# A change to a kernel

A Trainium2 kernel in Tile for eight cores. Each change is traced through the code before it is run; then its result is given, and at the end why.

## The inputs

From the reference program:

~~~python
kernel_name = 'mk_adaln_d1_jaxref_r4_08ee38'
~~~

The reference program's inputs, by name, type and shape, before any split over the cores:

~~~text
L0_attn_x: bfloat16 [4, 1024, 256]
L0_attn_wq: bfloat16 [256, 256]
L0_attn_bq: bfloat16 [256]
L0_attn_wk: bfloat16 [256, 256]
L0_attn_bk: bfloat16 [256]
L0_attn_wv: bfloat16 [256, 256]
L0_attn_bv: bfloat16 [256]
L0_attn_wg: bfloat16 [256, 256]
L0_attn_bg: bfloat16 [256]
L0_attn_wo: bfloat16 [256, 256]
L0_attn_bo: bfloat16 [256]
L0_attn_wd: bfloat16 [16, 256]
L0_attn_bd: bfloat16 [16]
L0_attn_gamma: bfloat16 [256]
L0_attn_beta: bfloat16 [256]
L0_ffn_norm_weight: bfloat16 [256]
L0_ffn_router_w: bfloat16 [8, 256]
L0_ffn_sw1: bfloat16 [256, 1024]
L0_ffn_sb1: bfloat16 [1024]
L0_ffn_sw2: bfloat16 [1024, 256]
L0_ffn_sb2: bfloat16 [256]
L0_ffn_ew1: bfloat16 [8, 256, 1024]
L0_ffn_eb1: bfloat16 [8, 1024]
L0_ffn_ew2: bfloat16 [8, 1024, 256]
L0_ffn_eb2: bfloat16 [8, 256]
L0_c: bfloat16 [4, 256]
L0_wmod: bfloat16 [256, 1536]
~~~

## The kernel

This version passes the check below. Parts that the changes do not touch are left out, as marked.

~~~python
import math
from contextlib import ExitStack, nullcontext
import ml_dtypes
import numpy as np
import concourse.bass as bass
import concourse.tile as tile
from concourse import mybir
from concourse.replica_groups import get_cc_xor_peer_info
from concourse.kernels.custom_comms.mesh import tile_mesh_allgather_device
F32 = mybir.dt.float32
BF = mybir.dt.bfloat16
I32 = mybir.dt.int32
U32 = mybir.dt.uint32
ACTF = mybir.ActivationFunctionType
ALU = mybir.AluOpType
AX = mybir.AxisListType
GROUPS = [list(range(8))]
BATCH = ("core_a", "core_b")
L_MIN = 1e-30
L_MAX = 1e30
ALPHA = 0.95
def input_shard_spec():
    d = {"L0_c": (BATCH, None), "L0_attn_x": (BATCH, None, None)}
    for n in ("wq", "wk", "wv", "wg", "wd"):
        d["L0_attn_" + n] = ("hbm", None)
    for n in ("bq", "bk", "bv", "bg", "bd", "gamma", "beta"):
        d["L0_attn_" + n] = ("hbm",)
    return d
def _tables():
# ... lines 30 to 55 left out
    small2 = np.concatenate([np.tile(np.arange(64.0), (128, 8)), (p[:, None] < p[None, :])], 1).astype(ml_dtypes.bfloat16)
    dlt = (p[:, None] + 128 * np.arange(7)[None, :]).astype(np.float32)
    dpos4 = 4.0 * np.maximum(p[:, None] - p[None, :], 0)
    f32t = np.concatenate(
        [dlt, (128.0 - p)[:, None], kone, np.tile(np.arange(8.0), (128, 1)), dpos4, np.ones((128, 128)) / 16384.0], 1
# ... lines 61 to 64 left out
    def __init__(self, tc, eng):
        self._tc, self._eng, self._last = tc, eng, None
    def __getattr__(self, name):
        fn = getattr(self._eng, name)
        def call(*a, **k):
            if self._last is None:
                self._last = fn(*a, **k)
            else:
                with self._tc.issue_after(self._last.ins):
                    self._last = fn(*a, **k)
            return self._last
        return call
def kernel(tc, ins, outs):
# ... lines 78 to 80 left out
    V, A, G, T = nc.vector, nc.scalar, nc.gpsimd, nc.tensor
# ... lines 82 to 87 left out
    with (
        tc.tile_pool(name="const", bufs=1) as cp,
        tc.tile_pool(name="wts", bufs=1) as wp,
        tc.tile_pool(name="work", bufs=2) as sp,
        tc.tile_pool(name="psS", bufs=2, space=bass.MemoryType.PSUM) as psS,
        tc.tile_pool(name="psO", bufs=2, space=bass.MemoryType.PSUM) as psO,
        tc.tile_pool(name="psG", bufs=2, space=bass.MemoryType.PSUM) as psG,
        ExitStack() as stack,
    ):
        def gen(name, dtype=F32):
            return psG.tile([128, 512 if dtype == F32 else 1024], dtype, name=name, tag="gen")
        def big(name, dtype=F32):
            return psS.tile([128, 1024 if dtype == F32 else 2048], dtype, name=name, tag="S")
        pid = nc.sync.partition_id()
        par = pid & 1
        attn_scope = tc.tile_pool(name="attn", bufs=1)
        ap = attn_scope.__enter__()
        setup = tc.tile_pool(name="setup", bufs=1)
        up = setup.__enter__()
        xf = g_("attn_x")
        xt = up.tile([128, 8, 256], BF, name="xt")
        small = cp.tile([128, small_np.shape[1]], BF, name="small")
        small2 = cp.tile([128, small2_np.shape[1]], BF, name="small2")
        f32t = cp.tile([128, f32_np.shape[1]], F32, name="f32t")
        ropet = ap.tile([128, 2, 1024], BF, name="ropet")
        wl = [up.tile([128, 256], BF, name=f"wl{i}") for i in range(4)]
        wmodA = up.tile([128, 2, 512], BF, name="wmodA")
        wmodB = ap.tile([128, 2, 1024], BF, name="wmodB")
        cT = up.tile([128, 2], BF, name="cT")
        bqk = up.tile([128, 2], BF, name="bqk")
        wdl = up.tile([8, 256], BF, name="wdl")
        brow = ap.tile([128, 2, 128], BF, name="brow")
        bdr = up.tile([128, 8], BF, name="bdr")
        gbr = ap.tile([128, 2, 128], BF, name="gbr")
        def bcast(ap1d, n):
            return ap1d.unsqueeze(0).to_broadcast([n, ap1d.shape[0]])
# ... lines 124 to 145 left out
        xo = cp.tile([128, 4, 256], BF, name="xo")
        nc.sync.dma_start(out=xo[:], in_=xflat[bass.ds(par * 512, 512), :].rearrange("(t p) e -> p t e", p=128))
        wol = cp.tile([128, 2, 2, 128], BF, name="wol")
        wo_v = g_("attn_wo")[:, :].rearrange("(t p) e -> p t e", p=128)
        for gg in range(2):
# ... lines 151 to 153 left out
        rwl = cp.tile([8, 256], BF, name="rwl")
        nc.sync.dma_start(out=rwl[:], in_=g_("ffn_router_w")[:, :])
        b1l = cp.tile([72, 128], BF, name="b1l")
        nc.sync.dma_start(out=b1l[0:64, :], in_=g_("ffn_eb1")[:, :].rearrange("e (j p) -> (e j) p", p=128))
        nc.sync.dma_start(out=b1l[64:72, :], in_=g_("ffn_sb1")[:].rearrange("(j p) -> j p", p=128))
        b2l = cp.tile([9, 256], BF, name="b2l")
        nc.sync.dma_start(out=b2l[0:8, :], in_=g_("ffn_eb2")[:, :])
        nc.sync.dma_start(out=b2l[8:9, :], in_=g_("ffn_sb2")[:].unsqueeze(0))
        nwl = cp.tile([128, 2], BF, name="nwl")
        nc.sync.dma_start(out=nwl[:], in_=g_("ffn_norm_weight")[:].rearrange("(k p) -> p k", p=128))
        nw = cp.tile([128, 2], F32, name="nw")
        bo = cp.tile([128, 256], BF, name="bo")
        nc.sync.dma_start(out=bo[:], in_=bcast(g_("attn_bo")[:], 128))
        w1 = wp.tile([128, 9, 2, 1024], BF, name="w1")
        w2 = wp.tile([128, 9, 8, 256], BF, name="w2")
# ... lines 169 to 173 left out
        ident = small[:, 0:128]
# ... lines 175 to 185 left out
        dummy = cp.tile([128, 512], BF, name="dummy")
        V.memset(dummy[:], 0.5)
        cst = cp.tile([128, 8], F32, name="cst")
        for j, v in enumerate((1e-5, 1e-8, -5.0 * math.log(2.0), 1e-30, 1.0, math.log(ALPHA))):
            V.memset(cst[:, j:j + 1], v)
        EPS5, EPS8, B5LN2, TINY, ONE, LNA = (cst[:, j:j + 1] for j in range(6))
        kTall = ap.tile([128, 8, 1024], BF, name="kTm")
        kTm = [[kTall[:, 4 * g + j, :] for j in range(4)] for g in range(2)]
        qaug = [ap.tile([128, 8, 4, 32], BF, name=f"qaug{g}") for g in range(2)]
        v1 = ap.tile([128, 8, 8, 17], BF, name="v1")
# ... lines 196 to 202 left out
        def rsqrt_act(dst, src, eps, n, scale=1.0, tag="rs"):
            t = sp.tile([128, n], F32, name=tag, tag=tag)
            A.activation(t[:], src, ACTF.Ln, bias=eps, scale=scale)
            A.activation(dst, t[:], ACTF.Exp, scale=-0.5)
        def sigmoid_act(dst, src, n, tag):
            t = sp.tile([128, n], F32, name=tag, tag=tag)
            V.tensor_scalar(t[:], src, -1.0, 40.0, ALU.mult, ALU.min)
            A.activation(t[:], t[:], ACTF.Exp)
            A.activation(t[:], t[:], ACTF.Ln, bias=ONE)
            A.activation(dst, t[:], ACTF.Exp, scale=-1.0)
        WT = [ap.tile([128, 2, 512], BF, name=f"WT{i}") for i in range(2)]
        def make_WT(i):
            for k in range(2):
                pw = gen("pw")
                T.matmul(pw[:], wl[i][:, 128 * k:128 * k + 128], pad, start=True, stop=True)
                A.activation(WT[i][:, k, :], pw[:], ACTF.Copy)
        xh = up.tile([128, 8, 256], BF, name="xh")
        stt = up.tile([128, 8, 6], F32, name="stt")
        mv = up.tile([128, 8, 2], F32, name="mv")
        rstd = up.tile([128, 8], F32, name="rstd")
        hT = ap.tile([128, 2, 1024], BF, name="hT")
        sg = up.tile([128, 2], F32, name="sg")
        def warm(n, pool=None):
            pd_ = psO.tile([128, 512], F32, name="pwarm", tag="og") if pool is None else big("pwarm")
            for _ in range(n):
                T.matmul(pd_[:, 0:512], dummy[:, 0:128], dummy[:], start=True, stop=True)
        warm(11)
        def fill(n, rhs):
            wtile = psO.tile([128, 512], F32, name="pfill", tag="og")
            for _ in range(n):
                T.matmul(wtile[:, 0:256], dummy[:, 0:128], rhs, start=True, stop=True)
        nmr = up.tile([128, 8], F32, name="nmr")
        scT = up.tile([128, 2], BF, name="scT")
        sac = cp.tile([128, 4], F32, name="sac")
        bcol = cp.tile([128, 4, 2], F32, name="bcol")
        scB = ap.tile([128, 2, 128], BF, name="scB")
        QTall = ap.tile([128, 2, 1024], BF, name="QTall")
        QT = [QTall[:, g, :] for g in range(2)]
        QTa = [ap.tile([128, 1024], BF, name=f"QTa{g}") for g in range(2)]
        ksq = [ap.tile([128, 2], F32, name=f"ksq{g}") for g in range(2)]
        def proj_mm(g, i, hf, r, k, pp):
            T.matmul(pp[:], WT[i][:, k, 256 * g + 128 * r:256 * g + 128 * r + 128], hT[:, k, 512 * hf:512 * hf + 512], start=(k == 0), stop=(k == 1))
        def proj_a(g, i, hf, pp):
            t1 = sp.tile([128, 512], BF, name="t1", tag="t1", bufs=3)
            V.scalar_tensor_tensor(t1[:], pp[:], bcol[:, 2 * g, i:i + 1], ropet[:, 0, 512 * hf:512 * hf + 512], ALU.add, ALU.mult)
            return t1
        def proj_b(g, i, hf, pp, t1):
            sl = slice(512 * hf, 512 * hf + 512)
            t2 = sp.tile([128, 512], BF, name="t2", tag="t2", bufs=3)
            V.scalar_tensor_tensor(t2[:], pp[:], bcol[:, 2 * g + 1, i:i + 1], ropet[:, 1, sl], ALU.add, ALU.mult)
            if i == 0:
                V.tensor_tensor(QT[g][:, sl], t1[:], t2[:], ALU.add)
            else:
                k_rows(g, sl, t1, t2)
                junk = sp.tile([128, 512], BF, name="junk", tag="junk", bufs=1)
                V.scalar_tensor_tensor(junk[:], t1[:], 1.0, t1[:], ALU.mult, ALU.mult, accum_out=ksq[g][:, hf:hf + 1])
        def k_rows(g, sl, t1, t2):
            for j in range(4):
                r = slice(32 * j, 32 * j + 32)
                eng = G if j > 0 else V
                eng.tensor_tensor(kTm[g][j][r, sl], t1[r, :], t2[r, :], ALU.add)
        def first_mm(i, hf):
            pb = [big("pp")[:, 0:512], psO.tile([128, 512], F32, name="pp1", tag="og")[:]]
            for r in range(2):
                for k in range(2):
                    T.matmul(pb[r], WT[i][:, k, 128 * r:128 * r + 128], hT[:, k, 512 * hf:512 * hf + 512], start=(k == 0), stop=(k == 1))
            return pb
        def first_t0(i, pb):
            t0 = sp.tile([128, 512], BF, name="t0", tag="t0")
            A.activation(t0[:], pb[0], ACTF.Identity, bias=bcol[:, 0, i:i + 1])
            return t0
        def k_bits(g):
            kb = sp.tile([128, 2, 4], BF, name="kb", tag="kb")
            for hf in range(2):
                V.tensor_scalar(kb[:, hf, :], blk, ksq[g][:, hf:hf + 1], None, ALU.mult)
            return kb
        def first_rope(i, hf, pb, t0, rows=True):
            sl = slice(512 * hf, 512 * hf + 512)
            t1 = sp.tile([128, 512], BF, name="t1", tag="t1", bufs=3)
            t2 = sp.tile([128, 512], BF, name="t2", tag="t2", bufs=3)
            V.scalar_tensor_tensor(t2[:], pb[1], bcol[:, 1, i:i + 1], ropet[:, 1, sl], ALU.add, ALU.mult)
            V.tensor_tensor(t1[:], t0[:], ropet[:, 0, sl], ALU.mult)
            if i == 0:
                V.tensor_tensor(QT[0][:, sl], t1[:], t2[:], ALU.add)
            elif rows:
                k_rows(0, sl, t1, t2)
            return t1, t2
        def first_ksq(hf, t0):
            junk = sp.tile([128, 512], BF, name="junk", tag="junk", bufs=1)
            A.activation(junk[:], t0[:], ACTF.Square, accum_out=ksq[0][:, hf:hf + 1])
        pn2s = [None, None]
        def q_norm_mm(g, q2, kb):
            pn2 = gen("pn2")
            for t in range(8):
                T.matmul(pn2[:, 4 * t:4 * t + 4], q2[:, 128 * t:128 * t + 128], blk, start=(t == 0), stop=True, skip_group_check=True)
            for hf in range(2):
                T.matmul(pn2[:, 32:36], ones_bf, kb[:, hf, :], start=False, stop=(hf == 1), skip_group_check=True)
            return pn2
        def q_norm_fin(g, pn2):
            k2 = sp.tile([128, 4], F32, name="k2", tag="k2")
            V.tensor_copy(k2[:], pn2[:, 32:36])
            pr = sp.tile([128, 8, 4], F32, name="pr", tag="pr")
            V.tensor_tensor(pr[:], pn2[:, 0:32].rearrange("p (t j) -> p t j", j=4), k2[:].unsqueeze(1).to_broadcast([128, 8, 4]), ALU.mult)
            A.activation(pr[:], pr[:], ACTF.Ln, bias=TINY, scale=1.0 / 1024.0)
            A.activation(qaug[g][:, :, :, 16], pr[:], ACTF.Exp, scale=0.5, bias=LNA)
        def q_square(g):
            q2 = sp.tile([128, 1024], BF, name="q2", tag="q2", bufs=1)
            V.tensor_tensor(q2[:], QT[g], QT[g], ALU.mult)
            return q2, k_bits(g)
        def q_shift(g):
            qa = qaug[g]
            pq = gen("pq", BF)
            for t in range(8):
                T.transpose(pq[:, 128 * t:128 * t + 128], qa[:, t, :, :].rearrange("p j c -> p (j c)"), ident)
            for hf in range(2):
                sl = slice(512 * hf, 512 * hf + 512)
                V.tensor_tensor(QTa[g][:, sl], QT[g][:, sl], pq[:, sl], ALU.add)
        hm = up.tile([128, 2], F32, name="hm")
        hmb = up.tile([128, 2, 128], BF, name="hmb")
        z = up.tile([128, 8], F32, name="z")
        pd = up.tile([128, 8], F32, name="pd")
        ld = ap.tile([128, 8], F32, name="ld")
        WvgT = ap.tile([128, 2, 256], BF, name="WvgT")
        wdT = up.tile([128, 2, 8], BF, name="wdT")
        Dh = ap.tile([128, 8, 128], BF, name="Dh")
        def decay_diag(h):
            (V if h == 0 else G).tensor_scalar(Dh[:, h, :], dpos4, ld[:, h:h + 1], None, ALU.mult)
        facl = up.tile([128, 8, 8], F32, name="facl")
        fac = ap.tile([128, 8, 8], F32, name="fac")
        Dq = fac[:, 7, :]
        ld4 = ap.tile([128, 8], F32, name="ld4")
        Vd = ap.tile([128, 28, 8, 17], BF, name="Vd")
        dbase = [0, 7, 13, 18, 22, 25, 27]
        def v_decay(g, d):
            n = 7 - d
            V.tensor_tensor(
                Vd[:, dbase[d]:dbase[d] + n, 4 * g:4 * g + 4, :],
                v1[:, d + 1:8, 4 * g:4 * g + 4, :],
                fac[:, d, 4 * g:4 * g + 4].unsqueeze(2).unsqueeze(1).to_broadcast([128, n, 4, 17]),
                ALU.mult,
            )
        last_mm = [None]
        def scores_of(kx, qx, dx, kt):
            ps = big("ps")
            tail = None
            for hf in range(2):
                diag = kt // 4 == hf
                tail = T.matmul(ps[:, 512 * hf:512 * hf + 512], kx[:, 128 * kt:128 * kt + 128], qx[:, 512 * hf:512 * hf + 512], start=True, stop=not diag, skip_group_check=True)
                if diag:
                    tail = T.matmul(ps[:, 128 * kt:128 * kt + 128], ident, dx, start=False, stop=True, skip_group_check=True)
            last_mm[0] = tail
            return ps
        def scores(h, kt):
            g, j = h // 4, h % 4
            return scores_of(kTm[g][j], QTa[g][:], Dh[:, h, :], kt)
        def aggr(t):
            V.bn_aggr(mv[:, t, :], stt[:, t, :])
        def x_hat(t):
            if t == 1:
                A.activation(xh[:, t, :], xt[:, t, :], ACTF.Identity, scale=rstd[:, t:t + 1], bias=nmr[:, t:t + 1])
            else:
                V.tensor_scalar(xh[:, t, :], xt[:, t, :], mv[:, t, 0:1], rstd[:, t:t + 1], ALU.subtract, ALU.mult)
        def w_mm(i):
            pws = [gen("pw"), gen("pw")]
            for k in range(2):
                T.matmul(pws[k][:], wl[i][:, 128 * k:128 * k + 128], pad, start=True, stop=True)
            return pws
        def w_out(i, k, pws):
            A.activation(WT[i][:, k, :], pws[k][:], ACTF.Copy)
        def flip(hf):
            px = [big("pxa", BF), psO.tile([128, 1024], BF, name="pxb", tag="og")]
            for t in range(4):
                for k in range(2):
                    T.transpose(px[k][:, 128 * t:128 * t + 128], xh[:, 4 * hf + t, 128 * k:128 * k + 128], ident)
            return px
        def h_in(hf, px, k):
            dst, src = hT[:, k, 512 * hf:512 * hf + 512], px[k][:, 0:512]
            if k == 0:
                A.activation(dst, src, ACTF.Identity, scale=sac[:, 2 + k:3 + k], bias=sac[:, k:k + 1])
            else:
                V.tensor_scalar(dst, src, sac[:, 2 + k:3 + k], sac[:, k:k + 1], ALU.mult, ALU.add)
        def v_mm(hf):
            pvv = gen("pvv") if hf == 0 else psO.tile([128, 512], F32, name="pvv1", tag="og")
            T.matmul(pvv[:].rearrange("p (t n) -> p t n", t=4), ones_bf[0:1, :], brow[0:1, 0, :].unsqueeze(1).to_broadcast([1, 4, 128]), start=True, stop=False, skip_group_check=True)
            for t4 in range(4):
                for k in range(2):
                    T.matmul(pvv[:, 128 * t4:128 * t4 + 128], hT[:, k, 512 * hf + 128 * t4:512 * hf + 128 * t4 + 128], WvgT[:, k, 0:128], start=False, stop=(k == 1), skip_group_check=True)
            return pvv
        def v_out(hf, pvv):
            dst, src = v1[:, 4 * hf:4 * hf + 4, :, 0:16], pvv[:].rearrange("p (t h c) -> p t h c", t=4, c=16)
            if hf == 0:
                A.activation(dst, src, ACTF.Copy)
            else:
                V.tensor_copy(dst, src)
        V, A, T = _InOrder(tc, nc.vector), _InOrder(tc, nc.scalar), _InOrder(tc, nc.tensor)
# ... lines 398 to 416 left out
        for ch in range(4):
# ... lines 418 to 464 left out
        q2s = sp.tile([128, 1024], BF, name="q2", tag="q2", bufs=1)
# ... lines 466 to 474 left out
        sgz = sp.tile([128, 8], F32, name="sgz", tag="sgz")
# ... lines 476 to 493 left out
        decay_diag(0)
        V.tensor_tensor(facl[:, 0:7, :], ld[:].unsqueeze(1).to_broadcast([128, 7, 8]), dlt.unsqueeze(2).to_broadcast([128, 7, 8]), ALU.mult)
        V.tensor_scalar(facl[:, 7, :], ld[:], d128, None, ALU.mult)
        V.tensor_scalar(ld4[:], ld[:], 4.0, None, ALU.mult)
# ... lines 498 to 503 left out
        V, A, T = nc.vector, nc.scalar, nc.tensor
        decay_diag(1)
        bc = cp.tile([128, 1024], F32, name="bc")
        gabo = cp.tile([128, 256], F32, name="gabo")
        def mod_rows(ch):
            pr = gen("pmr")
            for k in range(2):
                T.matmul(pr[:], scB[:, k, :], wmodB[:, k, 512 * ch:512 * ch + 512], start=(k == 0), stop=(k == 1))
            V.tensor_copy(bc[:, 512 * ch:512 * ch + 512], pr[:])
        def mod_floor():
            G.tensor_scalar(bc[:, 512:768], bc[:, 512:768], 1.0, None, ALU.add)
            for c0 in (0, 768):
                sgn = sp.tile([128, 256], F32, name="sgn", tag="sgn", bufs=1)
                v = bc[:, c0:c0 + 256]
                G.tensor_scalar(sgn[:], v, 0.0, 2.0, ALU.is_ge, ALU.mult)
                G.tensor_scalar(sgn[:], sgn[:], -1.0, None, ALU.add)
                G.tensor_tensor(v, v, sgn[:], ALU.mult)
                G.tensor_scalar(v, v, 0.25, None, ALU.max)
                G.tensor_tensor(v, v, sgn[:], ALU.mult)
            G.tensor_tensor(gabo[:], bc[:, 0:256], bo[:], ALU.mult)
            G.tensor_tensor(b2l[:], b2l[:], bc[0:9, 768:1024], ALU.mult)
            for q in range(2):
                G.tensor_tensor(w2[:, 8, 4 * q:4 * q + 4, :], w2[:, 8, 4 * q:4 * q + 4, :], bc[:, 768:1024].unsqueeze(1).to_broadcast([128, 4, 256]), ALU.mult)
        setup.__exit__(None, None, None)
        ptp = stack.enter_context(tc.tile_pool(name="pt", bufs=3, reuse_waits="tile"))
        slp = ptp
        krow = ptp.tile([128, 1024], F32, name="krow", bufs=1)
        nc.sync.dma_start(out=krow[:], in_=krow_d[:, :])
        gt = ap.tile([128, 8, 128], BF, name="gt")
        gz = ap.tile([128, 8, 128], BF, name="gz")
        ge = ap.tile([128, 8, 128], F32, name="ge")
        def g_half(hf):
            pg = gen("pgt")
            for t4 in range(4):
                for k in range(2):
                    T.matmul(pg[:, 128 * t4:128 * t4 + 128], hT[:, k, 512 * hf + 128 * t4:512 * hf + 128 * t4 + 128], WvgT[:, k, 128:256], start=(k == 0), stop=(k == 1), skip_group_check=True)
            V.tensor_tensor(gz[:, 4 * hf:4 * hf + 4, :], pg[:].rearrange("p (t c) -> p t c", t=4), brow[:, 1, :].unsqueeze(1).to_broadcast([128, 4, 128]), ALU.add)
            e = ge[:, 4 * hf:4 * hf + 4, :]
            V.tensor_scalar(e, gz[:, 4 * hf:4 * hf + 4, :], -1.0, 40.0, ALU.mult, ALU.min)
        def g_exp():
            A.activation(ge[:], ge[:], ACTF.Exp)
        def g_add():
            V.tensor_scalar(ge[:], ge[:], 1.0, None, ALU.add)
        def g_rec(t):
            V.reciprocal(ge[:, t, :], ge[:, t, :])
        gb = ap.tile([128, 8, 128], BF, name="gb")
        def g_mul():
            V.tensor_tensor(gz[:], gz[:], ge[:], ALU.mult)
        def g_mul2():
            V.tensor_tensor(gt[:], gz[:], gbr[:, 0, :].unsqueeze(1).to_broadcast([128, 8, 128]), ALU.mult)
            V.tensor_tensor(gb[:], gz[:], gbr[:, 1, :].unsqueeze(1).to_broadcast([128, 8, 128]), ALU.mult)
        woT = cp.tile([128, 2, 256], BF, name="woT")
        rwT = cp.tile([128, 2, 8], BF, name="rwT")
        b1c = cp.tile([128, 72], F32, name="b1c")
        xb = cp.tile([128, 4, 256], F32, name="xb")
        def consts_a():
            pwo = gen("pwo", BF)
            for gg in range(2):
                for mo in range(2):
                    T.transpose(pwo[:, 256 * gg + 128 * mo:256 * gg + 128 * mo + 128], wol[:, mo, gg, :], ident)
                T.transpose(pwo[:, 512 + 8 * gg:520 + 8 * gg], rwl[:, 128 * gg:128 * gg + 128], ident[0:8, 0:8])
            for gg in range(2):
                V.tensor_tensor(woT[:, gg, :], pwo[:, 256 * gg:256 * gg + 256], bc[:, 0:256], ALU.mult)
            V.tensor_copy(rwT[:].rearrange("p k n -> p (k n)"), pwo[:, 512:528])
        def consts_b():
            pb1 = gen("pb1", BF)
            T.transpose(pb1[:, 0:72], b1l[:], ident[0:72, 0:72])
            V.tensor_copy(b1c[:], pb1[:, 0:72])
            V.tensor_copy(nw[:], nwl[:])
            for t in range(4):
                G.tensor_tensor(xb[:, t, :], xo[:, t, :], gabo[:], ALU.add)
        pay = ap.tile([128, 8, 128], BF, name="pay")
        rcv = cp.tile([128, 2, 4, 128], BF, name="rcv")
        lG = ap.tile([128, 8, 8], F32, name="lG")
        lS = ap.tile([128, 8], F32, name="lS")
        def expo(ps):
            P = ptp.tile([128, 1024], BF, name="P", tag="P")
            A.activation(P[:], ps[:], ACTF.Exp, scale=0.25)
            return P
        def new_og():
            return psO.tile([128, 2, 8, 17], F32, name="og", tag="og")
        def weigh_of(vpast, vfut, kt, P, og):
            for qt in range(8):
                rhs, f = (vpast(qt), 0) if qt >= kt else (vfut(qt), 1)
                T.matmul(og[:, f, qt, :], P[:, 128 * qt:128 * qt + 128], rhs, start=(kt == 0 and qt == 0), stop=(kt == 7), skip_group_check=True)
        def weigh(h, kt, P, og):
            weigh_of(lambda q: v1[:, kt, h, :], lambda q: Vd[:, dbase[kt - q - 1] + q, h, :], kt, P, og)
        def finish_a(og, Dcol, l_out):
            o = sp.tile([128, 8, 17], F32, name="o", tag="o")
            V.tensor_copy(o[:], og[:, 0, :, :])
            V.scalar_tensor_tensor(o[:, 0:7, :], og[:, 1, 0:7, :], Dcol, o[:, 0:7, :], ALU.mult, ALU.add)
            V.tensor_scalar(l_out, o[:, :, 16], 1e-36, None, ALU.max)
            rl = sp.tile([128, 8], F32, name="rl", tag="rl")
            V.reciprocal(rl[:], l_out)
            on = sp.tile([128, 8, 16], F32, name="on", tag="on", bufs=6)
            sq = sp.tile([128, 8, 16], F32, name="sq", tag="sq")
            s2 = sp.tile([128, 2], F32, name="s2", tag="s2", bufs=3)
            V.scalar_tensor_tensor(on[:], o[:, :, 0:16], 1.0, rl[:].unsqueeze(2).to_broadcast([128, 8, 16]), ALU.mult, ALU.mult, accum_out=s2[:, 0:1])
            V.scalar_tensor_tensor(sq[:], on[:], 1.0, on[:], ALU.mult, ALU.mult, accum_out=s2[:, 1:2])
            return on, s2
        def finish_s(on, s2):
            pg = gen("pg")
            T.matmul(pg[:, 0:2], onesN, s2[:], start=True, stop=True)
            mg = sp.tile([128, 2], F32, name="mg", tag="mg", bufs=6)
            V.tensor_copy(mg[:], pg[:, 0:2])
            vr = sp.tile([128, 1], F32, name="vr", tag="vr", bufs=6)
            V.scalar_tensor_tensor(vr[:], mg[:, 0:1], mg[:, 0:1], mg[:, 1:2], ALU.mult, ALU.subtract)
            V.tensor_scalar(vr[:], vr[:], 0.0, -1.0, ALU.min, ALU.mult)
            return on, mg, vr
        def finish_b(cols, on, mg, vr):
            rg = sp.tile([128, 1], F32, name="rg", tag="rg")
            rsqrt_act(rg[:], vr[:], EPS5, 1, tag="rs2")
            V.scalar_tensor_tensor(on[:], on[:], mg[:, 0:1], gt[:, :, cols], ALU.subtract, ALU.mult)
            V.scalar_tensor_tensor(pay[:, :, cols], on[:], rg[:, 0:1], gb[:, :, cols], ALU.mult, ALU.add)
        def head_cols(h):
            return slice(16 * h, 16 * h + 16)
        def guard():
            lf = lG[:].rearrange("p j t -> p (j t)")
            ok = sp.tile([128, 64], F32, name="ok", tag="ok", bufs=1)
            okc = sp.tile([128, 1], F32, name="okc", tag="okc", bufs=1)
            V.tensor_scalar(ok[:], lf, L_MIN, None, ALU.is_ge)
            V.scalar_tensor_tensor(ok[:], lf, L_MAX, ok[:], ALU.is_le, ALU.mult, accum_out=okc[:])
            badb = sp.tile([128, 1], BF, name="badb", tag="badb", bufs=1)
            V.tensor_scalar(badb[:], okc[:], -1.0, 64.0, ALU.mult, ALU.add)
            pf = gen("pf")
            T.matmul(pf[0:1, 0:1], badb[:], ones_bf[:, 0:1], start=True, stop=True)
            fl = sp.tile([1, 1], I32, name="fl", tag="fl")
            V.tensor_copy(fl[:], pf[0:1, 0:1])
            return fl
        def redo(fl):
            fv = nc.values_load(fl[0:1, 0:1], min_val=0, max_val=8192)
            with tc.If(fv > 0):
                with tc.For_i(0, 8) as hv:
                    kc = slp.tile([128, 1024], BF, name="kc", tag="kc", bufs=1)
                    V.tensor_copy(kc[:], kTall[:, bass.ds(hv, 1), :].rearrange("p o n -> p (o n)"))
                    qc = slp.tile([128, 1024], BF, name="qc", tag="qc", bufs=1)
                    V.tensor_copy(qc[:], QTall[:, bass.ds(hv // 4, 1), :].rearrange("p o n -> p (o n)"))
                    sc1 = sp.tile([128, 2], F32, name="sc1", tag="sc1", bufs=1)
                    V.tensor_copy(sc1[:, 0:1], ld4[:, bass.ds(hv, 1)])
                    V.tensor_copy(sc1[:, 1:2], fac[:, 7, bass.ds(hv, 1)])
                    dc = slp.tile([128, 128], BF, name="dc", tag="dc", bufs=1)
                    V.tensor_copy(dc[:], Dh[:, bass.ds(hv, 1), :].rearrange("p o n -> p (o n)"))
                    vc = slp.tile([128, 8, 17], BF, name="vc", tag="vc", bufs=1)
                    V.tensor_copy(vc[:], v1[:, :, bass.ds(hv, 1), :].rearrange("p t o c -> p t (o c)"))
                    vdc = slp.tile([128, 28, 17], BF, name="vdc", tag="vdc", bufs=1)
                    V.tensor_copy(vdc[:], Vd[:, :, bass.ds(hv, 1), :].rearrange("p t o c -> p t (o c)"))
                    dmx = sp.tile([128, 8], F32, name="dmx", tag="dmx", bufs=1)
                    for qt in range(8):
                        ps = big("ps")
                        for hf in range(2):
                            T.matmul(ps[:, 512 * hf:512 * hf + 512], qc[:, 128 * qt:128 * qt + 128], kc[:, 512 * hf:512 * hf + 512], start=True, stop=True)
                        sc = ge[:].rearrange("p t c -> p (t c)")
                        V.tensor_scalar(sc, krow[:], -128.0 * qt, 0.0, ALU.add, ALU.max)
                        V.scalar_tensor_tensor(sc, sc, sc1[:, 0:1], ps[:], ALU.mult, ALU.add)
                        V.tensor_reduce(dmx[:, qt:qt + 1], sc, AX.X, ALU.max)
                    qa = qaug[0]
                    V.tensor_copy(qa[:, :, :, 16], dmx[:].unsqueeze(2).to_broadcast([128, 8, 4]))
                    pq = gen("pq", BF)
                    for t in range(8):
                        T.transpose(pq[:, 128 * t:128 * t + 128], qa[:, t, :, :].rearrange("p j c -> p (j c)"), ident)
                    qs = slp.tile([128, 1024], BF, name="qs", tag="qs", bufs=1)
                    V.tensor_tensor(qs[:], qc[:], pq[:], ALU.add)
                    og = gen("ogs")[:, 0:272].rearrange("p (f t c) -> p f t c", f=2, c=17)
                    for kt in range(8):
                        P = expo(scores_of(kc[:], qs[:], dc[:], kt))
                        weigh_of(lambda q: vc[:, kt, :], lambda q: vdc[:, dbase[kt - q - 1] + q, :], kt, P, og)
                    finish_b(bass.ds(hv * 16, 16), *finish_s(*finish_a(og, sc1[:, 1:2], lS[:])))
        def exchange():
            with tc.collective(replica_groups=GROUPS, shared_outs=[rcv[:]], sems=1, alternate_barrier_sems=True) as cc:
                (recv,) = cc.sems
                for arm in tc.SwitchCoreId([mybir.EngineType.Pool], n=128):
                    p = arm.logical % 2
                    peer = get_cc_xor_peer_info(arm.logical, 1, node_id_4=arm.node_id_4)
                    cc.remote_dma(rcv[:, 1], pay[:, 4 - 4 * p:8 - 4 * p, :], remote_sem=recv, pid=peer.peer_pid, routing_id=peer.peer_routing_id, dma_engine_mask=peer.peer_dma_mask)
                    cc.remote_dma(rcv[:, 0], pay[:, 4 * p:4 * p + 4, :], remote_sem=recv, pid=arm.pa.pnc, routing_id=arm.pa.rid, dma_engine_mask=peer.peer_dma_mask)
                cc.wait_inc(recv, 32, acquire=[rcv[:]])
        vd = [lambda d=d: v_decay(1, d) for d in range(7)]
        box = {}
        def pj(i, hf):
            def unit(r, k):
                if k == 0:
                    box["pp"] = gen("pp0")
                proj_mm(1, i, hf, r, k, box["pp"])
                if k == 1:
                    if r == 0:
                        box["t1"] = proj_a(1, i, hf, box["pp"])
                    else:
                        proj_b(1, i, hf, box["pp"], box["t1"])
            return [lambda r=r, k=k: unit(r, k) for r in range(2) for k in range(2)]
        def q_sq():
            box["q"] = q_square(1)
        def q_mm():
            q_norm_fin(1, q_norm_mm(1, *box["q"]))
        idle = lambda: None
        def decay_some(lo, hi):
            for h in range(lo, hi):
                decay_diag(h)
        def g_rec2(t):
            g_rec(t)
            g_rec(t + 1)
        bg = [lambda: decay_some(2, 4)]
        heads = [f for i, hf in ((1, 0), (1, 1), (0, 0), (0, 1)) for f in pj(i, hf)]
        for k, f in enumerate(heads):
            bg.append(f)
            if k % 4 == 3:
                bg.append(vd[k // 4])
        bg.append(lambda: (vd[4](), vd[5]()))
        bg += [q_sq, q_mm, vd[6], lambda: q_shift(1)]
        bg += [lambda: decay_some(4, 8), lambda: mod_rows(0), lambda: mod_rows(1), mod_floor, lambda: g_half(0), idle, lambda: g_half(1), g_exp, g_add]
        bg += [lambda t=t: g_rec2(t) for t in range(0, 8, 2)]
        bg += [g_mul, consts_a, idle, g_mul2, consts_b, idle, idle]
        its = [(h, kt) for h in range(8) for kt in range(8)]
        og, fin = None, None
        late = []
        for n, (h, kt) in enumerate(its):
            P = expo(sq_.pop(0))
            if n + 2 < len(its):
                sq_.append(scores(*its[n + 2]))
            if kt == 0:
                og = new_og()
            weigh(h, kt, P, og)
            if kt == 1 and fin is not None:
                mid = finish_a(fin[1], Dq[:, fin[0]:fin[0] + 1], lG[:, fin[0], :])
            elif bg:
                with tc.issue_after(last_mm[0].ins) if n + 2 < len(its) else nullcontext():
                    bg.pop(0)()
            elif late and kt != 0:
                finish_b(*late.pop(0))
            if kt == 3 and fin is not None:
                late.append((head_cols(fin[0]), *finish_s(*mid)))
            if kt == 7:
                fin = (h, og)
        while late:
            finish_b(*late.pop(0))
        r = finish_s(*finish_a(fin[1], Dq[:, 7:8], lG[:, 7, :]))
        fl = guard()
        finish_b(head_cols(7), *r)
# ... lines 741 to 746 left out
        fp = stack.enter_context(tc.tile_pool(name="ffn", bufs=2, reuse_waits="tile"))
        x2 = fp.tile([128, 4, 256], F32, name="x2", bufs=1)
        comb = cp.tile([128, 4, 9], F32, name="comb")
        over = cp.tile([128, 4, 8], F32, name="over")
        V.memset(comb[:, :, 8:9], 1.0)
        gbB = bc[:, 768:1024]
        HC = [dict(), dict()]
        def og1(name, dtype=F32):
            return psO.tile([128, 512 if dtype == F32 else 1024], dtype, name=name, tag="og")
        def pre_a(c):
            pt = gen("pt", BF)
            aT = fp.tile([128, 2, 2, 128], BF, name="aT", tag="aT")
            for tt in range(2):
                for gg in range(2):
                    T.transpose(pt[:, 256 * tt + 128 * gg:256 * tt + 128 * gg + 128], rcv[:, gg, 2 * c + tt, :], ident)
            A.activation(aT[:].rearrange("p t k n -> p (t k n)"), pt[:, 0:512], ACTF.Copy)
            po = og1("po")
            for tt in range(2):
                for gg in range(2):
                    T.matmul(po[:, 256 * tt:256 * tt + 256], aT[:, tt, gg, :], woT[:, gg, :], start=(gg == 0), stop=(gg == 1), skip_group_check=True)
            V.tensor_tensor(x2[:, 2 * c:2 * c + 2, :], po[:].rearrange("p (t n) -> p t n", t=2), xb[:, 2 * c:2 * c + 2, :], ALU.add)
        def pre_b(c):
            D = HC[c]
            mv2 = sp.tile([128, 2, 2], F32, name="mv2", tag="mv2")
            for tt in range(2):
                s6 = sp.tile([128, 6], F32, name="s6", tag="s6")
                V.bn_stats(s6[:], x2[:, 2 * c + tt, :])
                V.bn_aggr(mv2[:, tt, :], s6[:])
            r2 = sp.tile([128, 2], F32, name="r2", tag="r2")
            rsqrt_act(r2[:], mv2[:, :, 1], EPS5, 2, tag="rs3")
            h2 = fp.tile([128, 2, 256], F32, name="h2", tag="h2")
            hs = fp.tile([128, 256], F32, name="hs", tag="hs")
            ss = sp.tile([128, 2], F32, name="ss", tag="ss")
# ... lines 780 to 784 left out
            r3 = sp.tile([128, 2], F32, name="r3", tag="r3")
            rsqrt_act(r3[:], ss[:], EPS8, 2, scale=1.0 / 256.0, tag="rs4")
            nb = fp.tile([128, 2, 256], BF, name="nb", tag="nb")
# ... lines 788 to 792 left out
            nT = fp.tile([128, 2, 256], BF, name="nT", tag="nT")
# ... lines 794 to 797 left out
        def logits(c):
            if not pl_box:
                pl_box.append(og1("pl"))
            nT = HC[c]["nT"]
            for tt in range(2):
                t = 2 * c + tt
                for k in range(2):
                    T.matmul(pl_box[0][:, 8 * t:8 * t + 8], nT[:, k, 128 * tt:128 * tt + 128], rwT[:, k, :], start=(t == 0 and k == 0), stop=(k == 1), skip_group_check=True)
        S = fp.tile([128, 4, 8, 64], BF, name="S", bufs=1)
        combb = fp.tile([128, 4, 9], BF, name="combb", bufs=1)
        def route():
            pr = sp.tile([128, 4, 8], F32, name="prb", tag="prb")
            sigmoid_act(pr[:].rearrange("p t e -> p (t e)"), pl_box[0][:, 0:32], 32, "sgr")
            v8 = sp.tile([128, 4, 8], F32, name="v8", tag="v8")
            ix = sp.tile([128, 4, 8], U32, name="ix", tag="ix")
# ... lines 813 to 816 left out
            ixf = sp.tile([128, 4, 2], F32, name="ixf", tag="ixf")
            V.tensor_copy(ixf[:], ix[:, :, 0:2])
            io = iota8.unsqueeze(1).to_broadcast([128, 4, 8])
            eq = sp.tile([128, 2, 4, 8], F32, name="eq", tag="eq")
            for s in range(2):
                V.tensor_tensor(eq[:, s], io, ixf[:, :, s:s + 1].to_broadcast([128, 4, 8]), ALU.is_equal)
            sel = sp.tile([128, 4, 8], BF, name="sel", tag="sel")
# ... lines 824 to 827 left out
            posm = sp.tile([128, 4, 8], F32, name="posm", tag="posm")
# ... lines 829 to 832 left out
            den = sp.tile([128, 4, 1], F32, name="den", tag="den")
            V.scalar_tensor_tensor(den[:], v8[:, :, 0:1], 1e-6, v8[:, :, 1:2], ALU.add, ALU.add)
            V.reciprocal(den[:], den[:])
            w12 = sp.tile([128, 4, 2], F32, name="w12", tag="w12")
# ... lines 837 to 842 left out
        xg = fp.tile([128, 2, 8, 256], BF, name="xg", bufs=1)
# ... lines 844 to 857 left out
        CT = fp.tile([128, 2, 8, 128], BF, name="CT", bufs=1)
        wsl = fp.tile([128, 2, 8], F32, name="wsl", bufs=1)
        cbT = fp.tile([9, 512], BF, name="cbT", bufs=1)
# ... lines 861 to 882 left out
        def relu(dst, src, b, on_act):
            if on_act:
                A.activation(dst, src, ACTF.Relu, bias=b)
            else:
                V.tensor_scalar(dst, src, b, 0.0, ALU.add, ALU.max)
        def hidden(w1e, b1e, rhs, act=(0, 2, 4, 5, 6)):
            hh = fp.tile([128, 8, 256], BF, name="hh", tag="hh", bufs=4)
            for q in range(2):
                ph = big("ph")
                for j4 in range(4):
                    jj = q * 4 + j4
                    for k in range(2):
                        T.matmul(ph[:, 256 * j4:256 * j4 + 256], w1e[:, k, 128 * jj:128 * jj + 128], rhs(k), start=(k == 0), stop=(k == 1), skip_group_check=True)
                for j4 in range(4):
                    relu(hh[:, q * 4 + j4, :], ph[:, 256 * j4:256 * j4 + 256], b1e[:, q * 4 + j4:q * 4 + j4 + 1], q * 4 + j4 in act)
            return hh
        acc = []
        def shared(c):
            hh = hidden(w1[:, 8, :, :], b1c[:, 64:72], lambda k: HC[c]["nT"][:, k, :], (0, 1, 2, 4, 5, 6) if c == 0 else tuple(range(8)))
            if c == 0:
                acc.extend(gen(f"acc{tt}")[:].rearrange("p (c n) -> p c n", c=2) for tt in range(2))
            for tt in range(2):
                for jj in range(8):
                    T.matmul(acc[tt][:, c, :], hh[:, jj, 128 * tt:128 * tt + 128], w2[:, 8, jj, :], start=(c == 0 and jj == 0), stop=False, skip_group_check=True)
        def bias2():
            for c in range(2):
                for tt in range(2):
                    T.matmul(acc[tt][:, c, :], cbT[:, 256 * c + 128 * tt:256 * c + 128 * tt + 128], b2l[:], start=False, stop=False, skip_group_check=True)
        def hid_e(e):
            return hidden(w1[:, e, :, :], b1c[:, 8 * e:8 * e + 8], lambda k: xg[:, k, e, :])
        def out_half(e, hg, c, py, y, last):
            for jj in range(8):
                T.matmul(py[:, 256 * c:256 * c + 256], hg[:, jj, 128 * c:128 * c + 128], w2[:, e, jj, :], start=(jj == 0 and (c == 0 or last)), stop=(jj == 7), skip_group_check=True)
            V.scalar_tensor_tensor(y[:, c, :], py[:, 256 * c:256 * c + 256], wsl[:, c, e:e + 1], gbB, ALU.mult, ALU.mult)
        def new_y():
            return fp.tile([128, 2, 256], BF, name="y", tag="y", bufs=4)
        def out_e(e, hg):
            py = og1("py")
            y = new_y()
            for c in range(2):
                for jj in range(8):
                    T.matmul(py[:, 256 * c:256 * c + 256], hg[:, jj, 128 * c:128 * c + 128], w2[:, e, jj, :], start=(c == 0 and jj == 0), stop=(jj == 7), skip_group_check=True)
            for c in range(2):
                V.scalar_tensor_tensor(y[:, c, :], py[:, 256 * c:256 * c + 256], wsl[:, c, e:e + 1], gbB, ALU.mult, ALU.mult)
            return y
        def combine_half(e, y, c):
            for tt in range(2):
                r = slice(64 * tt, 64 * tt + 64)
                T.matmul(acc[tt][:, c, :], CT[r, c, e, :], y[r, c, :], start=False, stop=(e == 7), skip_group_check=True)
        def combine(e, y):
            for c in range(2):
                combine_half(e, y, c)
        def overflow_flag():
            ov = sp.tile([128, 1], F32, name="ov", tag="ov")
            ob2 = sp.tile([128, 32], F32, name="ob2", tag="ob2")
            V.tensor_scalar(ob2[:], over[:].rearrange("p t e -> p (t e)"), 0.0, None, ALU.is_gt)
            V.tensor_reduce(ov[:], ob2[:], AX.X, ALU.add)
            ovb = sp.tile([128, 1], BF, name="ovb", tag="ovb")
            V.tensor_copy(ovb[:], ov[:])
            pf = og1("pf2")
            T.matmul(pf[0:1, 0:1], ovb[:], ones_bf[:, 0:1], start=True, stop=True)
            f2 = sp.tile([1, 1], I32, name="f2", tag="f2")
            V.tensor_copy(f2[:], pf[0:1, 0:1])
            return f2
        def overflow(f2):
            fv2 = nc.values_load(f2[0:1, 0:1], min_val=0, max_val=4096)
            with tc.If(fv2 > 0):
                with tc.For_i(0, 8) as ev_:
                    b1x = sp.tile([128, 8], F32, name="b1x", tag="b1x", bufs=1)
                    ovx = sp.tile([128, 4], F32, name="ovx", tag="ovx", bufs=1)
                    V.tensor_copy(b1x[:], b1c[:, bass.ds(ev_ * 8, 8)])
                    V.tensor_copy(ovx[:], over[:, :, bass.ds(ev_, 1)].rearrange("p t o -> p (t o)"))
                    for c in range(2):
                        hh = hidden(w1[:, bass.ds(ev_, 1), :, :].rearrange("p o k n -> p (o k) n"), b1x[:], lambda k: HC[c]["nT"][:, k, :])
                        w2e = w2[:, bass.ds(ev_, 1), :, :].rearrange("p o k n -> p (o k) n")
                        for tt in range(2):
# ... lines 959 to 961 left out
                            tmp = fp.tile([128, 256], F32, name="hs", tag="hs")
# ... lines 963 to 965 left out
        evs = [fp.tile([128, 8, 512], BF, name=f"ev{c}", bufs=1) for c in range(2)]
        for c in range(2):
            G.memset(evs[c][:], 0.0)
        def send_half(cc, c):
            ob = fp.tile([128, 2, 256], BF, name="ob", tag="ob")
# ... lines 971 to 1028 left out
~~~

## The check

Each version is built for the chip and then run in the instruction-level simulator with its race detector on. The run must end, and the outputs must be finite and agree with the reference within bounds. A version can fail by a data race, a semaphore race, a deadlock, NaN or inf, wrong values, a read of memory that it has not written, or a refusal by the build. The simulator fills memory that was never written with NaN and refuses most reads of bytes that still belong to an earlier tile. Tile gives a tile its slot at its first write; tiles of one tag take their slots in the order in which the code first writes them, while other ready work may be reordered; a deadlock over slots is found when the kernel is built. The race detector takes semaphore waits and drains, with what follows from them, as order. Queue order serves between TensorE's matmuls and transposes, except in the row-tile case below; on another engine it does not order a compute instruction's write after an earlier compute instruction's read, whatever the distance. It also counts as data races, when nothing orders them, two engines on one PSUM bank and 32-partition quadrant, reads included; two matmuls from different row tiles of one tiling mode into one bank and quadrant; and two Pool instructions in which different Q7 cores both read or both write the same 16 partitions, the cores being counted from each operand's start partition. A wait on an engine's compute instruction covers its earlier compute instructions. Most reads of SBUF or PSUM bytes last written under another tensor's name are refused, padding included.

## Change 1, to the kernel above

~~~diff
--- before.py
+++ after.py
@@ -505,11 +505,13 @@
         decay_diag(1)
         bc = cp.tile([128, 1024], F32, name="bc")
         gabo = cp.tile([128, 256], F32, name="gabo")
-        def mod_rows(ch):
-            pr = gen("pmr")
-            for k in range(2):
-                T.matmul(pr[:], scB[:, k, :], wmodB[:, k, 512 * ch:512 * ch + 512], start=(k == 0), stop=(k == 1))
-            V.tensor_copy(bc[:, 512 * ch:512 * ch + 512], pr[:])
+        parts = {}
+        def mod_rows(ch, k):
+            if k == 0:
+                parts["m"] = gen("pmr")
+            T.matmul(parts["m"][:], scB[:, k, :], wmodB[:, k, 512 * ch:512 * ch + 512], start=(k == 0), stop=(k == 1))
+            if k == 1:
+                V.tensor_copy(bc[:, 512 * ch:512 * ch + 512], parts["m"][:])
         def mod_floor():
             G.tensor_scalar(bc[:, 512:768], bc[:, 512:768], 1.0, None, ALU.add)
             for c0 in (0, 768):
@@ -532,14 +534,16 @@
         gt = ap.tile([128, 8, 128], BF, name="gt")
         gz = ap.tile([128, 8, 128], BF, name="gz")
         ge = ap.tile([128, 8, 128], F32, name="ge")
-        def g_half(hf):
-            pg = gen("pgt")
-            for t4 in range(4):
+        def g_half(hf, q):
+            if q == 0:
+                parts["g"] = gen("pgt")
+            pg = parts["g"]
+            for t4 in (2 * q, 2 * q + 1):
                 for k in range(2):
                     T.matmul(pg[:, 128 * t4:128 * t4 + 128], hT[:, k, 512 * hf + 128 * t4:512 * hf + 128 * t4 + 128], WvgT[:, k, 128:256], start=(k == 0), stop=(k == 1), skip_group_check=True)
-            V.tensor_tensor(gz[:, 4 * hf:4 * hf + 4, :], pg[:].rearrange("p (t c) -> p t c", t=4), brow[:, 1, :].unsqueeze(1).to_broadcast([128, 4, 128]), ALU.add)
-            e = ge[:, 4 * hf:4 * hf + 4, :]
-            V.tensor_scalar(e, gz[:, 4 * hf:4 * hf + 4, :], -1.0, 40.0, ALU.mult, ALU.min)
+            if q == 1:
+                V.tensor_tensor(gz[:, 4 * hf:4 * hf + 4, :], pg[:].rearrange("p (t c) -> p t c", t=4), brow[:, 1, :].unsqueeze(1).to_broadcast([128, 4, 128]), ALU.add)
+                V.tensor_scalar(ge[:, 4 * hf:4 * hf + 4, :], gz[:, 4 * hf:4 * hf + 4, :], -1.0, 40.0, ALU.mult, ALU.min)
         def g_exp():
             A.activation(ge[:], ge[:], ACTF.Exp)
         def g_add():
@@ -556,15 +560,18 @@
         rwT = cp.tile([128, 2, 8], BF, name="rwT")
         b1c = cp.tile([128, 72], F32, name="b1c")
         xb = cp.tile([128, 4, 256], F32, name="xb")
-        def consts_a():
-            pwo = gen("pwo", BF)
-            for gg in range(2):
+        def consts_a(gg):
+            if gg == 0:
+                parts["w"] = gen("pwo", BF)
+            pwo = parts["w"]
+            if gg < 2:
                 for mo in range(2):
                     T.transpose(pwo[:, 256 * gg + 128 * mo:256 * gg + 128 * mo + 128], wol[:, mo, gg, :], ident)
-                T.transpose(pwo[:, 512 + 8 * gg:520 + 8 * gg], rwl[:, 128 * gg:128 * gg + 128], ident[0:8, 0:8])
-            for gg in range(2):
                 V.tensor_tensor(woT[:, gg, :], pwo[:, 256 * gg:256 * gg + 256], bc[:, 0:256], ALU.mult)
-            V.tensor_copy(rwT[:].rearrange("p k n -> p (k n)"), pwo[:, 512:528])
+            else:
+                for k in range(2):
+                    T.transpose(pwo[:, 512 + 8 * k:520 + 8 * k], rwl[:, 128 * k:128 * k + 128], ident[0:8, 0:8])
+                V.tensor_copy(rwT[:].rearrange("p k n -> p (k n)"), pwo[:, 512:528])
         def consts_b():
             pb1 = gen("pb1", BF)
             T.transpose(pb1[:, 0:72], b1l[:], ident[0:72, 0:72])
@@ -576,6 +583,8 @@
         rcv = cp.tile([128, 2, 4, 128], BF, name="rcv")
         lG = ap.tile([128, 8, 8], F32, name="lG")
         lS = ap.tile([128, 8], F32, name="lS")
+        vrA = ap.tile([128, 8], F32, name="vrA")
+        rgA = ap.tile([128, 8], F32, name="rgA")
         def expo(ps):
             P = ptp.tile([128, 1024], BF, name="P", tag="P")
             A.activation(P[:], ps[:], ACTF.Exp, scale=0.25)
@@ -595,26 +604,25 @@
             V.tensor_scalar(l_out, o[:, :, 16], 1e-36, None, ALU.max)
             rl = sp.tile([128, 8], F32, name="rl", tag="rl")
             V.reciprocal(rl[:], l_out)
-            on = sp.tile([128, 8, 16], F32, name="on", tag="on", bufs=6)
+            on = sp.tile([128, 8, 16], F32, name="on", tag="on", bufs=7)
             sq = sp.tile([128, 8, 16], F32, name="sq", tag="sq")
             s2 = sp.tile([128, 2], F32, name="s2", tag="s2", bufs=3)
             V.scalar_tensor_tensor(on[:], o[:, :, 0:16], 1.0, rl[:].unsqueeze(2).to_broadcast([128, 8, 16]), ALU.mult, ALU.mult, accum_out=s2[:, 0:1])
             V.scalar_tensor_tensor(sq[:], on[:], 1.0, on[:], ALU.mult, ALU.mult, accum_out=s2[:, 1:2])
             return on, s2
-        def finish_s(on, s2):
+        def finish_s(on, s2, vr):
             pg = gen("pg")
             T.matmul(pg[:, 0:2], onesN, s2[:], start=True, stop=True)
-            mg = sp.tile([128, 2], F32, name="mg", tag="mg", bufs=6)
+            mg = sp.tile([128, 2], F32, name="mg", tag="mg", bufs=7)
             V.tensor_copy(mg[:], pg[:, 0:2])
-            vr = sp.tile([128, 1], F32, name="vr", tag="vr", bufs=6)
-            V.scalar_tensor_tensor(vr[:], mg[:, 0:1], mg[:, 0:1], mg[:, 1:2], ALU.mult, ALU.subtract)
-            V.tensor_scalar(vr[:], vr[:], 0.0, -1.0, ALU.min, ALU.mult)
-            return on, mg, vr
-        def finish_b(cols, on, mg, vr):
-            rg = sp.tile([128, 1], F32, name="rg", tag="rg")
-            rsqrt_act(rg[:], vr[:], EPS5, 1, tag="rs2")
+            V.scalar_tensor_tensor(vr, mg[:, 0:1], mg[:, 0:1], mg[:, 1:2], ALU.mult, ALU.subtract)
+            V.tensor_scalar(vr, vr, 0.0, -1.0, ALU.min, ALU.mult)
+            return on, mg
+        def finish_r(rg, vr, n):
+            rsqrt_act(rg, vr, EPS5, n, tag=f"rs2_{n}")
+        def finish_b(cols, rg, on, mg):
             V.scalar_tensor_tensor(on[:], on[:], mg[:, 0:1], gt[:, :, cols], ALU.subtract, ALU.mult)
-            V.scalar_tensor_tensor(pay[:, :, cols], on[:], rg[:, 0:1], gb[:, :, cols], ALU.mult, ALU.add)
+            V.scalar_tensor_tensor(pay[:, :, cols], on[:], rg, gb[:, :, cols], ALU.mult, ALU.add)
         def head_cols(h):
             return slice(16 * h, 16 * h + 16)
         def guard():
@@ -667,7 +675,10 @@
                     for kt in range(8):
                         P = expo(scores_of(kc[:], qs[:], dc[:], kt))
                         weigh_of(lambda q: vc[:, kt, :], lambda q: vdc[:, dbase[kt - q - 1] + q, :], kt, P, og)
-                    finish_b(bass.ds(hv * 16, 16), *finish_s(*finish_a(og, sc1[:, 1:2], lS[:])))
+                    vr1 = sp.tile([128, 2], F32, name="vr1", tag="vr1", bufs=1)
+                    on, mg = finish_s(*finish_a(og, sc1[:, 1:2], lS[:]), vr1[:, 0:1])
+                    finish_r(vr1[:, 1:2], vr1[:, 0:1], 1)
+                    finish_b(bass.ds(hv * 16, 16), vr1[:, 1:2], on, mg)
         def exchange():
             with tc.collective(replica_groups=GROUPS, shared_outs=[rcv[:]], sems=1, alternate_barrier_sems=True) as cc:
                 (recv,) = cc.sems
@@ -709,12 +720,15 @@
                 bg.append(vd[k // 4])
         bg.append(lambda: (vd[4](), vd[5]()))
         bg += [q_sq, q_mm, vd[6], lambda: q_shift(1)]
-        bg += [lambda: decay_some(4, 8), lambda: mod_rows(0), lambda: mod_rows(1), mod_floor, lambda: g_half(0), idle, lambda: g_half(1), g_exp, g_add]
-        bg += [lambda t=t: g_rec2(t) for t in range(0, 8, 2)]
-        bg += [g_mul, consts_a, idle, g_mul2, consts_b, idle, idle]
+        bg += [lambda: (decay_some(4, 8), g_half(0, 0)), lambda: g_half(0, 1), lambda: g_half(1, 0), lambda: g_half(1, 1)]
+        bg += [lambda: mod_rows(0, 0), lambda: (g_exp(), mod_rows(0, 1)), g_add, lambda: (g_rec2(0), mod_rows(1, 0)), lambda: mod_rows(1, 1)]
+        bg += [lambda: (mod_floor(), g_rec2(2)), lambda: g_rec2(4), lambda: g_rec2(6), g_mul, lambda: consts_a(0), lambda: consts_a(1), g_mul2, lambda: consts_a(2), consts_b]
         its = [(h, kt) for h in range(8) for kt in range(8)]
         og, fin = None, None
-        late = []
+        late, ready = [], 0
+        def fin_b():
+            h, on, mg = late.pop(0)
+            finish_b(head_cols(h), rgA[:, h:h + 1], on, mg)
         for n, (h, kt) in enumerate(its):
             P = expo(sq_.pop(0))
             if n + 2 < len(its):
@@ -727,17 +741,23 @@
             elif bg:
                 with tc.issue_after(last_mm[0].ins) if n + 2 < len(its) else nullcontext():
                     bg.pop(0)()
-            elif late and kt != 0:
-                finish_b(*late.pop(0))
+            elif late and (late[0][0] < ready or ready == 0 or n >= 60):
+                if late[0][0] >= ready:
+                    lo, ready = ready, late[-1][0] + 1
+                    finish_r(rgA[:, lo:ready], vrA[:, lo:ready], ready - lo)
+                else:
+                    fin_b()
             if kt == 3 and fin is not None:
-                late.append((head_cols(fin[0]), *finish_s(*mid)))
+                late.append((fin[0], *finish_s(*mid, vrA[:, fin[0]:fin[0] + 1])))
             if kt == 7:
                 fin = (h, og)
+        assert ready == 7
         while late:
-            finish_b(*late.pop(0))
-        r = finish_s(*finish_a(fin[1], Dq[:, 7:8], lG[:, 7, :]))
+            fin_b()
+        on, mg = finish_s(*finish_a(fin[1], Dq[:, 7:8], lG[:, 7, :]), vrA[:, 7:8])
         fl = guard()
-        finish_b(head_cols(7), *r)
+        finish_r(rgA[:, 7:8], vrA[:, 7:8], 1)
+        finish_b(head_cols(7), rgA[:, 7:8], on, mg)
         warm(14, big)
         redo(fl)
         exchange()
~~~

### Trace

1. The hunks, in order.
 - `mod_rows(ch, k)` splits one two-matmul group over two background items; its tile stays in `parts["m"]` (tag gen, 2 slots).
 - `g_half(hf, q)` splits eight matmuls into two fours; `parts["g"]`, then `gz`, `ge`.
 - `consts_a(gg)` becomes three items on `parts["w"]`; `woT`, `rwT`.
 - `vrA`, `rgA` [128, 8] F32 are new in `ap`.
 - `on` and `mg` go from 6 to 7 bufs; the tags vr and rg go; `finish_r` is split out with tags rs2_5, rs2_2, rs2_1.
 - `redo` gets `vr1` [128, 2].
 - `bg` is reordered; `late` holds `(h, on, mg)`, and `ready` batches the rsqrt.
 - The tail uses column 7.

2. Positions in `bg`. The unchanged front is 1 + 16 + 4 + 1 + 4 = 26 items, indices 0 to 25. The new part is 4 + 5 + 9 = 18, so 44 in all. An item is popped at every n except 9, 17, 25, 33, 41, 49, 57, where `finish_a` runs. Hence n=0..8 takes 0..8, n=10..16 takes 9..15, n=18..24 takes 16..22, n=26..32 takes 23..29, n=34..40 takes 30..36, n=42..48 takes 37..43. The list is empty from n=49.

3. Is `Dh[:, 4..7]` written before it is read? `decay_some(4, 8)` is index 26, n=29. `scores(4, 0)` is traced at n=30 by `sq_.append(scores(*its[n + 2]))`. `q_shift(1)` is index 25, n=28, so `QTa[1]` is ready too. `vd[6]` is index 24, n=27, ahead of `weigh(4, 0)` at n=32. All producers are traced first, so Tile attaches true read-after-write waits.

4. Can the split PSUM tiles exhaust the two gen slots? `pgt` opens at n=29 and closes at n=30; the next lives n=31 to 32. `pmr` lives n=34 to 35, then n=37 to 38. `pwo` opens at n=44 and closes at n=47; `pb1` is at n=48. The other gen user is `pg`, at n=11, 19, 27, 35, 43, 51, 59. At n=35 the background runs before `finish_s`, so `pmr` already has its last reader when `pg` is first written. At most two are wanted together, and no holder's closing access comes after a third first write. No slot cycle.

5. Does the open group survive the gap? `mod_rows(0, 0)` has start=True and `mod_rows(0, 1)` start=False, stop=True, on the same 512 columns. Scores write psS, weigh writes psO, and gen tiles own separate banks. The Trainium skill's PSUM page says that a first_mm clears the written-bits only in its own bank and quadrants, so k=1 adds to k=0. The `V.tensor_copy` comes only under k == 1, reading a finished sum.

6. `g_half`: q=0 covers t4 0 and 1, q=1 covers 2 and 3. Each t4 finishes k=0, k=1 before the next start, so clearing bits costs no open partial sum. The DVE read follows at q == 1, when all 512 columns are written. Four calls fill `gz` and `ge` 0:4 and 4:8; `g_exp` (index 31) follows index 29.

7. The gate chain: `g_exp` 31, `g_add` 32, `g_rec2` of 0, 2, 4, 6 at 33, 35, 36, 37, `g_mul` 38, `g_mul2` 41. Every pair of t is inverted once, before the product. `ge` is the scratch of `redo` only later.

8. The modulation chain: `bc[:, 0:512]` at 31, `bc[:, 512:1024]` at 34, `mod_floor` at 35. `consts_a(0)` at 39 reads `bc[:, 0:256]` after flooring, and `consts_b` at 43 reads `gabo` after it. The Pool steps are those of before, still from partition 0; no new Pool neighbour pair changes start partitions.

9. `consts_a`: DVE now reads columns 0:256 of `pwo` before TensorE writes 256:512 of the same bank. Is that a bank conflict? It is one tile, and Tile's bank tracking serializes a same-bank pair of two engines within a tensor, so the later transposes wait for the DVE read. The bf16 transposes start at even columns with even runs (256, 384, 512, 520), so by the PSUM page's pairing rule each element lands at its own address and no earlier columns change. The rwl transposes share one row position. `rwT` reads 512:528, both halves written in the same item. Closed.

10. Run `late`. Appends: h=0 at n=11, 1 at 19, 2 at 27, 3 at 35, 4 at 43. At n=50: `ready == 0`, late[0][0]=0, so lo=0 and ready=5; `finish_r(rgA[:, 0:5], vrA[:, 0:5], 5)`. n=51 to 55: `fin_b` for heads 0 to 4; head 5 is appended at n=51. n=56: 5 < 5 is false, nothing. n=58, 59: nothing; 6 is appended at n=59. n=60: lo=5, ready=7, n=2. n=61, 62: heads 5 and 6. n=63: `late` is empty. `assert ready == 7` holds. `gt` and `gb` date from n=46.

11. Is every `vrA` column written before the batch? Columns 0..4 come from `finish_s` at n=11..43, before n=50; 5 and 6 at n=51, 59, before n=60; 7 in the tail before its `finish_r`. `rgA` follows the same ranges. `t` is [128, n] with n = 5, 2, 1, matching src and dst. Overlap of later columns is tracked by Tile.

12. Buffers: `on` of heads 0 to 5 are live at n=49, six. Heads 0 to 4 are freed by n=55, before head 6 at n=57. The peak is six of seven, likewise `mg`. `s2`, bufs=3, is read two iterations later.

13. `redo`: `vr1[:, 0:1]` is written by `finish_s`, read by `finish_r` into `vr1[:, 1:2]`, then used by `finish_b` as a [P, 1] F32 scalar. Every call has the new arity. All operands start at partition 0 in SBUF, so no quadrant mismatch arises.

14. Space: `on` +512 B, `mg` +32, rs2 tags about +128, `vr1` +32, `ap` +64, less vr 192 and rg 64: about +512 B. The total cannot be formed, as table and other lines are left out; growth is small.

15. Weighing: no fault was found. The riskiest new access is the DVE read of `pwo` between two TensorE writes to its bank, closed by Tile's same-tensor bank ordering; next is the batched `vrA[:, lo:ready]`, closed by the `late.append` at kt == 3 that precedes it. The forecast is that the version passes, with the unseen space total as the main residue.

Verdict before the run: it passes the check (chance of passing: 88 in 100).

### Result

The version passed the check.

## Why change 1 passed

A near version read memory that it had not written, or went out of bounds:

~~~text
concourse.bass_interp.WorkerFailure: Worker process crashed during simulation: 1 (exit code 1), 2 (exit code 1), 3 (exit code 1), 4 (exit code 1), 5 (exit code 1), 6 (exit code 1), 7 (exit code 1), 8 (exit code 1)
Worker 1 raised RuntimeError: Attempt to read data for sbuf tensor rgA_566 (id: 107) accessed memory that's uninitialized
(The other workers' errors are in this exception's `raised`, and on stderr.)
~~~

From that version to this one:

~~~diff
--- before.py
+++ after.py
@@ -726,5 +726,5 @@
         its = [(h, kt) for h in range(8) for kt in range(8)]
         og, fin = None, None
-        late = []
+        late, ready = [], 0
         def fin_b():
             h, on, mg = late.pop(0)
@@ -742,10 +742,9 @@
                 with tc.issue_after(last_mm[0].ins) if n + 2 < len(its) else nullcontext():
                     bg.pop(0)()
-            elif late and n >= 48:
-                if n == 48:
-                    finish_r(rgA[:, 0:5], vrA[:, 0:5], 5)
-                elif n == 60:
-                    finish_r(rgA[:, 5:7], vrA[:, 5:7], 2)
-                elif late[0][0] < 5 or n > 60:
+            elif late and (late[0][0] < ready or ready == 0 or n >= 60):
+                if late[0][0] >= ready:
+                    lo, ready = ready, late[-1][0] + 1
+                    finish_r(rgA[:, lo:ready], vrA[:, lo:ready], ready - lo)
+                else:
                     fin_b()
             if kt == 3 and fin is not None:
@@ -753,4 +752,5 @@
             if kt == 7:
                 fin = (h, og)
+        assert ready == 7
         while late:
             fin_b()
~~~

The riskiest place is the batched rsqrt: `fin_b` reads `rgA[:, h:h + 1]`, so some `finish_r` must have written that column first. The rule is the checker's, and the message shows a case of it: most reads of SBUF bytes never written are refused.

The near version tied the first batch to `if n == 48:`, inside a branch that comes after `elif bg:`. The lines above are all that differ, so its list is the 44 items printed here and n=48 pops the last one, `consts_b`, so `finish_r(rgA[:, 0:5], vrA[:, 0:5], 5)` is never issued. n=49 runs `finish_a`. At n=50 `late[0][0] < 5` holds, and `fin_b` reads column 0 of `rgA`. The message names `rgA_566` as uninitialized; it gives no column, so column 0 is likely.

This version decides by state, not by one exact iteration (`n >= 60` only opens the branch for the second batch): `if late[0][0] >= ready:` issues the batch before any `fin_b` that needs it. The first call comes at n=50 and covers heads 0 to 4 (`ready` becomes 5); the second, at n=60, covers 5 and 6. `assert ready == 7` would stop the build if a batch had been skipped. Column 7 is written in the tail by `finish_r(rgA[:, 7:8], vrA[:, 7:8], 1)`.

On a chip. No chip run of this version is shown, and a pass in the simulator leaves that open.

The trace in hindsight. The forecast was right. Step 10 decided it, resting on the 44-item count of step 2; recounted, the list empties at n=48, the batches fall at n=50 and n=60, and the `fin_b` calls at n=51 to 55, 61 and 62. Step 11 adds that the `vrA` columns precede them.

Step 4 is false where it says "The other gen user is `pg`": `pp0`, `pn2`, `pq` and `pf` are gen tiles too. `pn2` (n=26) and `pq` (n=28) are finished within their items before `pgt` opens at n=29, so its conclusion stands. Step 12 overcounts `mg`: head 5's is first written at n=51, after `fin_b` has used head 0's in code order, so at most five are live, not six; seven slots suffice either way.

Step 14 left the space total open because lines are left out; the passing build settles it. The pass also settles the bank doubt of step 9 for the checker only.

To carry over. When work is batched into a loop's idle branch, count which iterations reach that branch: a step keyed to one exact iteration is lost if an earlier branch takes it. Key the producer to state that its consumer also tests.
